# A change to a kernel

A Trainium2 kernel in raw Bass for eight cores. Each change is traced through the code before it is run; then its result is given, and at the end why.

## The inputs

From the reference program:

~~~python
kernel_name = 'mk_recurrent_d1_jaxref_1024_e7d087'
def setup_inputs(seed: int = 0):
    np.random.seed(seed)
    _w = jnp.asarray
    def _L0_attn_setup():
        import jax, jax.numpy as jnp
        import numpy as np
        B, T, V = (4, 4096, 1024)
        NB = 64
        C = 256
        key = jax.random.key(seed)
        ks = jax.random.split(key, 8)
        return {'x': jax.random.normal(ks[0], (B, T, V), dtype=jnp.float32), 'basis': jax.random.normal(ks[1], (V, 2 * NB), dtype=jnp.float32), 'q_coeffs': jax.random.normal(ks[2], (C, 2 * NB), dtype=jnp.float32) * 0.02, 'k_coeffs': jax.random.normal(ks[3], (C, 2 * NB), dtype=jnp.float32) * 0.02, 'v_coeffs': jax.random.normal(ks[4], (C, 2 * NB), dtype=jnp.float32) * 0.02, 'o_coeffs': jax.random.normal(ks[5], (C, 2 * NB), dtype=jnp.float32) * 0.02, 'decay_logit': jnp.float32(3.0), 'out_scale': jnp.float32(0.1)}
    _L0_attn_in = _L0_attn_setup()
    def _L0_ffn_setup():
        import jax, jax.numpy as jnp
        import numpy as np
        B, S, D_MODEL, D_HIDDEN = (4, 2048, 1024, 4096)
        def act_quant(x):
            scale = 127.0 / jnp.clip(jnp.max(jnp.abs(x), axis=-1, keepdims=True), 1e-05)
            return jnp.clip(jnp.round(x * scale), -128, 127) / scale
        def weight_quant(w):
            scale = 1.0 / jnp.clip(jnp.mean(jnp.abs(w)), 1e-05)
            return jnp.clip(jnp.round(w * scale), -1, 1) / scale
        def bit_linear(x, w):
            xq = x + jax.lax.stop_gradient(act_quant(x) - x)
            wq = w + jax.lax.stop_gradient(weight_quant(w) - w)
            return jnp.einsum('bsd,hd->bsh', xq, wq)
        def depthwise_conv1d(x_bcl, w, b):
            y = jax.lax.conv_general_dilated(x_bcl, w, window_strides=(1,), padding=[(1, 1)], dimension_numbers=('NCH', 'OIH', 'NCH'), feature_group_count=x_bcl.shape[1])
            return y + b[None, :, None]
        key = jax.random.key(seed)
        ks = jax.random.split(key, 5)
        lim1 = 1.0 / np.sqrt(D_MODEL)
        lim2 = 1.0 / np.sqrt(D_HIDDEN)
        limc = 1.0 / np.sqrt(3.0)
        return {'x': jax.random.normal(ks[0], (B, S, D_MODEL), dtype=jnp.float32), 'w1': jax.random.uniform(ks[1], (D_HIDDEN, D_MODEL), jnp.float32, -lim1, lim1), 'conv_w': jax.random.uniform(ks[2], (D_HIDDEN, 1, 3), jnp.float32, -limc, limc), 'conv_b': jax.random.uniform(ks[3], (D_HIDDEN,), jnp.float32, -limc, limc), 'w2': jax.random.uniform(ks[4], (D_MODEL, D_HIDDEN), jnp.float32, -lim2, lim2)}
    _L0_ffn_in = _L0_ffn_setup()
    _d = {
        "L0_attn_x": _L0_attn_in["x"],
        "L0_attn_basis": _L0_attn_in["basis"],
        "L0_attn_q_coeffs": _L0_attn_in["q_coeffs"],
        "L0_attn_k_coeffs": _L0_attn_in["k_coeffs"],
        "L0_attn_v_coeffs": _L0_attn_in["v_coeffs"],
        "L0_attn_o_coeffs": _L0_attn_in["o_coeffs"],
        "L0_attn_decay_logit": _L0_attn_in["decay_logit"],
        "L0_attn_out_scale": _L0_attn_in["out_scale"],
        "L0_ffn_w1": _L0_ffn_in["w1"],
        "L0_ffn_conv_w": _L0_ffn_in["conv_w"],
        "L0_ffn_conv_b": _L0_ffn_in["conv_b"],
        "L0_ffn_w2": _L0_ffn_in["w2"],
    }
    _x0 = _d["L0_attn_x"]
    _d["L0_attn_x"] = jax.random.normal(jax.random.fold_in(jax.random.key(seed), 1), (16, 2048, 1024), dtype=_x0.dtype)
    del _x0
    return _d
~~~

## The kernel

This version passes the check below. Parts that the changes do not touch are left out, as marked.

~~~python
import numpy as np
import concourse.bass as bass
import concourse.mybir as mybir
from concourse.bass_utils import run_bass_kernel_spmd
from contextlib import ExitStack
F32 = mybir.dt.float32
BF16 = mybir.dt.bfloat16
F16 = mybir.dt.float16
F8 = mybir.dt.float8e4
I32 = mybir.dt.int32
AF = mybir.ActivationFunctionType
ALU = mybir.AluOpType
AX = mybir.AxisListType
# ... lines 14 to 17 left out
ROWS = NB_BATCH * S_FULL
D = 1024
H = 4096
C = 256
NB = 128
GT = 256
HC = H // 128
DCK = D // 128
HSW = GT + 2
GPB = S_FULL // GT
NG = ROWS // GT
# ... lines 29 to 31 left out
MAGIC = 12582912.0
SEED = float(0x5f3759df)
W1M, SW1, W2M, SW2, LND, DCN, OSC, DVC, DLG, SIG, SE, MSUM = range(12)
VAR, RST, NWT, NMR, MX1, MD1, R1, SCL, MX2, MD2, R2 = range(12, 34, 2)
SCG = 34
# ... lines 37 to 42 left out
def host_consts():
    i = np.arange(128)
    eye = np.eye(128, dtype=np.float32)
    return dict(
        emat=np.maximum(i[:, None] - i[None, :] - 1, 0).astype(np.float32),
        mmat=(i[:, None] > i[None, :]).astype(np.float32),
        eyef=eye,
        onem=np.ones((128, 128), np.float32),
# ... lines 51 to 53 left out
def build_nc():
# ... lines 55 to 57 left out
    for name, shape in [
            ("x", [ROWS, D]), ("basis", [D, NB]), ("basisT", [NB, D]),
            ("qc", [C, NB]), ("kc", [C, NB]), ("vc", [C, NB]),
            ("oc", [C, NB]), ("w1r", [NP, 128, 2048]),
            ("w2r", [NP, 128, 2048]), ("convw", [128, HC * 3]),
            ("convb", [128, HC]), ("dlogit", [1]),
            ("oscale", [1])] + [(k, list(v.shape))
# ... lines 65 to 72 stand in the diff
        return nc.alloc_sbuf_tensor_at("sb_" + name, shape, dtype, offset=offset)
    def sbuf(name, shape, dtype):
        nonlocal top
        size = {F32: 4, I32: 4, BF16: 2, F16: 2, F8: 1}[dtype]
        for s in shape[1:]:
            size *= s
        t = at(name, shape, dtype, top)
        top += (size + 31) // 32 * 32
        return t
    w1q = sbuf("w1q", [128, HC, DCK, 128], F8)
    zone = top
    ring = [sbuf("h%d" % i, [128, HC, HSW], F16) for i in range(3)]
    slot_at = [zone + 16512 * (s // 2) + 8192 * (s % 2) for s in range(6)]
    diag_at = top
    diag = sbuf("diag", [128, HC * 3, 128], F16)
# ... lines 88 to 95 left out
    raw = [at("raw%d" % s, [128, 2048], F32, slot_at[s]) for s in range(14)]
# ... lines 97 to 99 left out
    xqb = sbuf("xqb", [128, 2, D], BF16)
    xqT_at = top
    xqT = [sbuf("xqT%d" % i, [128, DCK, GT], BF16) for i in range(2)]
    basis_f = at("basis_f", [128, DCK, NB], F32, xqT_at)
    basisT_f = at("basisT_f", [128, D], F32, xqT_at + 4096)
    xnT_at = top
    xnT = sbuf("xnT", [128, DCK, GT], BF16)
    coef_f = at("coef_f", [128, 4, 2, NB], F32, xnT_at)
    basis = sbuf("basis", [128, DCK, NB], BF16)
    basisT = sbuf("basisT", [128, D], BF16)
    eyef = sbuf("eyef", [128, 128], F32)
# ... lines 111 to 117 stand in the diff
    mqk = sbuf("mqk", [128, 128], BF16)
    convw = sbuf("convw", [128, HC * 3], F32)
    convb = sbuf("convb", [128, HC], F32)
    cols = sbuf("cols", [128, 40], F32)
    sums = sbuf("sums", [128, 2, 16], F32)
    bst = sbuf("bst", [128, 2, 2, 6], F32)
    mv = sbuf("mv", [128, 2, 2], F32)
    scolb = [sbuf("scolb%d" % i, [128, GT], F32) for i in range(2)]
# ... lines 126 to 132 stand in the diff
    vw = sbuf("vw", [128, 2, 128], BF16)
    xbd = sbuf("xbd", [128, 2, 128], BF16)
# ... lines 135 to 155 stand in the diff
    def col(i, n=1):
        return cols[:, i:i + n]
    def bf(bank):
        return bank[:, 0:512].bitcast(BF16)
    def slot_loads(s, upto):
        order = (PASS1_SLOT + [2, 3] + W2A_SLOT + W2B_SLOT)[:upto]
        return order.count(s)
    N_RE, N_W2A, N_W2B = 16, 18, 34
# ... lines 164 to 168 left out
    def sync_program(y):
        for dst, src in [
                (xin[:, :, :], din["x"][row0(0):row0(0) + GT, :].rearrange(
                    "(a p) d -> p a d", p=128))]:
            y.dma_start(out=dst, in_=src).then_inc(S["xl"], 16)
# ... lines 174 to 186 left out
        for dst, src in consts:
            y.dma_start(out=dst, in_=src,
                        allow_slow_non_contiguous=True).then_inc(S["const"], 16)
# ... lines 190 to 201 left out
        for p in range(-1, NG + 3):
            for m in range(16):
                t = 16 * p + m
                if p == 0 and m == 3:
                    for j in (14, 15):
                        y.wait_ge(S["w1q"], j - 11)
# ... lines 208 to 210 left out
                if 4 <= t < 20:
                    j = t - 4
                    if j < 2:
                        y.wait_ge(S["w1q"], j + 5)
                    else:
                        y.wait_ge(S["ws2"], j - 1)
# ... lines 217 to 219 left out
                if 20 <= t < 36:
                    j = t - 20
                    s = W2B_SLOT[j]
                    if j == 0:
                        y.wait_ge(S["w1q"], 14)
                    elif j < 3:
                        y.wait_ge(S["ws2"], 14 + j)
# ... lines 227 to 229 left out
                    y.dma_start(out=raw[s][:, :], in_=din["w2r"][j]).then_inc(
                        S["raw%d" % s], 16)
                if m in (1, 9) and 0 <= p - 3:
                    i, tl = p - 3, m // 8
                    y.wait_ge(S["fin"], 2 * i + tl + 1)
                    r = row0(i) + tl * 128
                    y.dma_start(out=out_ap[r:r + 128, :],
                                in_=g[:, :]).then_inc(S["st"], 16)
                    if 2 * i + tl + 1 < 2 * NG:
                        load_res(y, 2 * i + tl + 1)
# ... lines 240 to 267 stand in the diff
    def load_x(y, e):
        y.wait_ge(S["xn"], 4 * e)
        y.dma_start(out=xin[:, :, :],
                    in_=din["x"][row0(e):row0(e) + GT, :].rearrange(
                        "(a p) d -> p a d", p=128)).then_inc(S["xl"], 16)
    def load_res(y, k):
        r = row0(k // 2) + (k % 2) * 128
        y.dma_start(out=xres[:, :],
                    in_=din["x"][r:r + 128, :]).then_inc(S["xr"], 16)
    def tensor_program(t):
        t.wait_ge(S["const"], 16 * 16)
        for a, b, o in ((0, 1, 0), (2, 3, 128)):
            for cc in range(2):
                mm = t.matmul(out=psG[:, o:o + 128], lhsT=coef_f[:, a, cc, :],
                              rhs=coef_f[:, b, cc, :], start=(cc == 0),
                              stop=(cc == 1))
        mm.then_inc(S["pcst"], 1)
        t.wait_ge(S["cst"], 1)
        def turn(src, tl, bank, n):
            o = bf(bank)
            for dk in range(DCK):
                mm = t.transpose(out=o[:, dk * 128:(dk + 1) * 128],
                                 in_=src[:, tl, dk * 128:(dk + 1) * 128],
                                 identity=eye_b[:, :])
            mm.then_inc(S["pT"], 1)
        def f1(p, m):
            k = 16 * p + m
            if m == 0:
                t.wait_ge(S["te"], 4 * p + 4)
            if p == 0:
                t.wait_ge(S["w1q"], m + 1)
            if k >= 2:
                t.wait_ge(S["hev"], k - 1)
            for cc in range(2):
                for dk in range(DCK):
                    mm = t.matmul(out=psAB[m % 2][:, cc * 256:(cc + 1) * 256],
                                  lhsT=w1q[:, 2 * m + cc, dk, :],
                                  rhs=xqT[p % 2][:, dk, :],
                                  start=(dk == 0), stop=(dk == DCK - 1))
            mm.then_inc(S["pf1"], 1)
        def cv(i, n):
            if n == 0:
                t.wait_ge(S["rh"], i + 1)
                if i == 2:
                    t.wait_ge(S["re2"], 1)
# ... lines 313 to 319 stand in the diff
                for kk in range(3):
                    mm = t.matmul(out=psCD[n % 2][:, cc * 256:(cc + 1) * 256],
                                  lhsT=diag[:, (2 * n + cc) * 3 + kk, :],
                                  rhs=ring[i % 3][:, 2 * n + cc, kk:kk + GT],
                                  start=(kk == 0), stop=(kk == 2))
            mm.then_inc(S["pcv"], 1)
        def f2(i, k):
            tl, q = k // 8, k % 8
            if tl == 0:
                t.wait_ge(S["hq"], 8 * i + q + 1)
            if q == 0:
                t.wait_ge(S["gate"], 2 * (2 * i + tl))
            for c in range(4 * q, 4 * q + 4):
                for o, bank in ((0, psE), (512, psF)):
                    mm = t.matmul(out=bank[:, 0:512],
                                  lhsT=ring[i % 3][:, c, 1 + tl * 128:
                                                   129 + tl * 128],
                                  rhs=w2q[:, c, o:o + 512],
                                  start=(c == 0), stop=(c == HC - 1))
            mm.then_inc(S["pf2"], 1)
        def sx(i, tl):
            banks = (psH, psG) if tl else (psG, psH)
            t.wait_ge(S["sx"], 2 * (2 * i + tl))
# ... lines 343 to 354 stand in the diff
            e = p + 1
            has_e = 0 <= e < NG
            done = 4 * (p - 3)
            if m in (0, 8) and 0 <= p - 3 < NG:
                sx(p - 3, m // 8)
            if has_e and m == 1:
                t.wait_ge(S["xn"], 4 * e + 2)
# ... lines 362 to 368 stand in the diff
            if has_e and m == 2:
                t.wait_ge(S["xn"], 4 * e + 4)
                if p >= 3:
                    t.wait_ge(S["sx"], done + 2)
# ... lines 373 to 378 stand in the diff
                                  stop=(dk == DCK - 1))
                mm.then_inc(S["pXB"], 1)
            if m == 4 and p == 1:
                t.wait_ge(S["ws2"], 16)
                t.wait_ge(S["te"], 4 * e + 2)
                t.matmul(out=psH[:, 0:16], lhsT=onem[:, :], rhs=sums[:, 1, :],
                         start=True, stop=True).then_inc(S["pm"], 1)
            if m == 4 and 0 <= p - 2 < NG:
                i = p - 2
                t.wait_ge(S["amd"], i + 1)
                if has_e:
                    t.wait_ge(S["te"], 4 * e + 2)
                elif p >= 3:
                    t.wait_ge(S["sx"], done + 2)
                o = psH[:, 0:512].bitcast(F16)
                for tl in range(2):
                    mm = t.transpose(out=o[:, tl * 128:(tl + 1) * 128],
                                     in_=am[:, tl * 128:(tl + 1) * 128],
                                     identity=eye_h[:, :])
# ... lines 398 to 433 stand in the diff
                if not fresh:
                    t.matmul(out=bank[:, 0:128], lhsT=sbf[:, :],
                             rhs=qfT[:, tl * 128:(tl + 1) * 128],
                             start=False, stop=True)
# ... lines 438 to 460 stand in the diff
                if 0 <= p < NG:
                    f1(p, m)
                u = k - 16 - LC
                if 0 <= u < 16 * NG:
                    cv(u // 16, u % 16)
                misc(p, m)
                u = k - 32 - LF
                if 0 <= u < 16 * NG:
                    f2(u // 16, u % 16)
    def vector_program(v):
        n_vs = 0
        def chain(inst):
            nonlocal n_vs
            n_vs += 1
            inst.then_inc(S["vs"], 1)
            v.wait_ge(S["vs"], n_vs)
        def ts(out, in0, s1, s2, op0, op1=None, **kw):
            if op1 is None:
                return v.tensor_scalar(out=out, in0=in0, scalar1=s1, scalar2=s2,
                                       op0=op0, **kw)
            return v.tensor_scalar(out=out, in0=in0, scalar1=s1, scalar2=s2,
                                   op0=op0, op1=op1, **kw)
        v.wait_ge(S["const"], 16 * 16)
# ... lines 484 to 488 left out
        v.wait_ge(S["pcst"], 1)
        v.tensor_copy(out=mqk[:, :], in_=psG[:, 0:128])
        v.tensor_copy(out=wi[:, 0:128], in_=psG[:, 128:256]).then_inc(S["cst"], 1)
        v.wait_ge(S["amsk"], 1)
        v.tensor_tensor(out=dtmask[:, :], in0=dtmask[:, :], in1=mmat[:, :],
                        op=ALU.mult).then_inc(S["cst"], 1)
        v.wait_ge(S["cst"], 2)
        def stats(e, tl):
            v.wait_ge(S["xl"], 16 * (e + 1))
            if tl == 0 and e:
                v.wait_ge(S["nwt"], e)
            for k in range(2):
                inst = v.bn_stats(out=bst[:, tl, k, :],
                                  in_=xin[:, tl, k * 512:(k + 1) * 512])
            chain(inst)
            inst = v.bn_aggr(out=mv[:, tl, :], in_=bst[:, tl, :, :])
# ... lines 505 to 510 left out
            ts(col(RST, 2).bitcast(I32), col(RST, 2).bitcast(I32), -1.0, SEED,
               ALU.mult, ALU.add).then_inc(S["bn"], 1)
        def absmax_x(e, tl):
            v.wait_ge(S["xn"], 4 * e + (1 if tl else 3))
            inst = v.reduce_max(out=col(MX1 + tl), in_=xn32[:, tl, :], axis=AX.X,
                                apply_absolute_value=True)
            if tl == 0:
                chain(inst)
# ... lines 519 to 527 stand in the diff
            chain(ts(xn32[:, tl, :], xn32[:, tl, :], col(R1 + tl), MAGIC,
                     ALU.mult, ALU.add))
            ts(xqb[:, tl, :], xn32[:, tl, :], MAGIC, None,
               ALU.subtract).then_inc(S["xq"], 1)
        def sum_w1(j):
            s = PASS1_SLOT[j]
            v.wait_ge(S["raw%d" % s], 16 * slot_loads(s, j + 1))
            v.reduce_sum(out=sums[:, 0, j:j + 1], in_=raw[s][:, :], axis=AX.X,
                         apply_absolute_value=True).then_inc(S["sum1"], 1)
        def mean_w(w, bank, k):
            v.wait_ge(S["pm"], k)
            chain(v.reduce_sum(out=col(MSUM), in_=bank[:, 0:16], axis=AX.X))
            mslot, sslot = (W2M, SW2) if w else (W1M, SW1)
            chain(ts(col(mslot), col(MSUM), 1.0 / float(D * H), 1e-5,
                     ALU.mult, ALU.max))
            inst = v.reciprocal(out=col(sslot), in_=col(mslot))
            inst.then_inc(S["w2m" if w else "w1m"], 1)
            v.wait_ge(S["w2m" if w else "w1m"], 1)
        def quant_w(w, j):
            if w == 0:
                s = j if j < 14 else j - 12
                dst = w1q[:, 2 * j:2 * j + 2, :, :].rearrange("p a b c -> p (a b c)")
# ... lines 550 to 563 stand in the diff
                v.wait_ge(S["w2q"], 16 if m else 11)
            v.wait_ge(S["pf1"], 16 * p + m + 1)
            v.tensor_tensor(
                out=ring[p % 3][:, 2 * m:2 * m + 2, 1:GT + 1],
                in0=psAB[m % 2][:, 0:512].rearrange("p (a q) -> p a q", a=2),
# ... lines 569 to 608 stand in the diff
                    out=qs[:, :, :], in0=hv,
                    in1=rb.ap().unsqueeze(1).broadcast_to([128, 4, GT]),
                    op=ALU.mult).then_inc(S["qm"], 1)
            else:
                v.wait_ge(S["qm"], 8 * i + k + 1)
                ts(hv, qs[:, :, :], MAGIC, MAGIC, ALU.add,
                   ALU.subtract).then_inc(S["hq"], 1)
        def attention_q(e):
            v.wait_ge(S["v1e"], 3 * e + 3)
            v.tensor_tensor(
                out=qfT[:, :].rearrange("p (a q) -> p a q", a=2),
                in0=psG[:, 0:256].rearrange("p (a q) -> p a q", a=2),
                in1=qrow.ap().unsqueeze(1).broadcast_to([128, 2, 128]),
                op=ALU.mult).then_inc(S["qf"], 1)
        def attention_mask(e):
# ... lines 624 to 635 stand in the diff
            if first(e) and tl == 1:
                inst = v.tensor_copy(out=s32[:, :], in_=bank[:, 128:256])
            else:
                inst = v.scalar_tensor_tensor(
                    out=s32[:, :], in0=s32[:, :], scalar=col(DCN),
                    in1=bank[:, 128:256], op0=ALU.mult, op1=ALU.add)
            inst.then_inc(S["su"], 1)
        def final(i, tl, hh):
            k = 2 * i + tl
            bank = (psG, psH)[hh ^ tl]
            gs = g[:, hh * 512:(hh + 1) * 512]
            v.wait_ge(S["gate"], 2 * k + hh + 1)
            v.wait_ge(S["ps"], 2 * k + hh + 1)
            v.tensor_tensor(out=gs, in0=gs, in1=bank[:, 0:512],
                            op=ALU.mult).then_inc(S["sx"], 1)
        def add_res(i, tl):
            k = 2 * i + tl
            v.wait_ge(S["xr"], 16 * (k + 1))
            v.wait_ge(S["sx"], 2 * k + 2)
            v.tensor_tensor(out=g[:, :], in0=g[:, :], in1=xres[:, :],
                            op=ALU.add).then_inc(S["fin"], 1)
        for p in phases:
            e = p + 1
            has_e = 0 <= e < NG
            has_a = 0 <= p + 2 < NG
            for m in range(16):
# ... lines 662 to 697 left out
                if has_e:
                    if m == 1:
                        absmax_x(e, 1)
                    if m == 2:
                        absmax_x(e, 0)
                        if p >= 0:
                            scale_col(e)
# ... lines 705 to 717 stand in the diff
                    scale_col(0)
    def scalar_program(s):
        def copy(out, in_, **kw):
            return s.activation(out=out, in_=in_, func=AF.Identity, **kw)
        s.wait_ge(S["const"], 16 * 16)
        s.activation(out=col(SIG), in_=col(DLG), func=AF.Sigmoid).then_inc(
            S["acol"], 1)
        s.wait_ge(S["acol"], 1)
        s.activation(out=col(LND), in_=col(SIG), func=AF.Ln).then_inc(S["acol"], 1)
        s.wait_ge(S["acol"], 2)
# ... lines 728 to 730 left out
        s.activation(out=dtmask[:, :], in_=dtmask[:, :], func=AF.Exp,
                     scale=col(LND)).then_inc(S["amsk"], 1)
        s.wait_ge(S["amsk"], 1)
        def norm(e, tl, b16):
            if tl == 1 and not b16:
                s.wait_ge(S["nwt"], e + 1)
                s.wait_ge(S["xl"], 16 * (e + 1))
                if e:
                    s.wait_ge(S["xq"], 2 * e)
                    s.wait_ge(S["pT"], 4 * (e - 1) + 2)
            dst = xnb if b16 else xn32
            copy(dst[:, tl, :], xin[:, tl, :], bias=col(NMR + tl),
                 scale=col(RST + tl)).then_inc(S["xn"], 1)
        def scale_w(w, j):
            if w == 0:
                sl = j if j < 14 else j - 12
                if j >= 14:
                    s.wait_ge(S["raw%d" % sl], 16 * slot_loads(sl, N_RE + j - 13))
                else:
                    s.wait_ge(S["raw%d" % sl], 16 * slot_loads(sl, N_RE))
                s.wait_ge(S["w1m"], 1)
            else:
                sl = W2B_SLOT[j]
                s.wait_ge(S["raw%d" % sl], 16 * slot_loads(sl, N_W2B + j + 1))
                s.wait_ge(S["w2m"], 1)
            copy(raw[sl][:, :], raw[sl][:, :],
                 scale=col(SW2 if w else SW1)).then_inc(
                     S["w2s" if w else "w1s"], 1)
        def sum_w2(j):
            sl = W2A_SLOT[j]
            s.wait_ge(S["raw%d" % sl], 16 * slot_loads(sl, N_W2A + j + 1))
            s.activation(out=raw[sl][:, :], in_=raw[sl][:, :], func=AF.Abs,
                         accum_out=sums[:, 1, j:j + 1]).then_inc(S["ws2"], 1)
        def silu(i, n):
            if n == 0:
                s.wait_ge(S["rh"], min(i + 2, NG))
            s.wait_ge(S["pcv"], 16 * i + n + 1)
            for cc in range(2):
                inst = s.activation(
                    out=ring[i % 3][:, 2 * n + cc, 1:GT + 1],
# ... lines 771 to 780 stand in the diff
                s.activation(out=g[:, hh * 512:(hh + 1) * 512],
                             in_=bank[:, 0:512], func=AF.Silu,
                             scale=col(SCG + 2 * (i % 2) + tl)).then_inc(
                                 S["gate"], 1)
        def turned(e, k):
            tl = 1 - k % 2
# ... lines 787 to 839 stand in the diff
        n_g = 0
        def newton(e):
            gp.wait_ge(S["bn"], e + 1)
            if e:
                gp.wait_ge(S["xn"], 4 * e)
            for _ in range(3):
                step(gp.tensor_tensor(out=col(NWT, 2), in0=col(RST, 2),
                                      in1=col(RST, 2), op=ALU.mult))
# ... lines 848 to 856 left out
            gp.tensor_scalar(out=col(NMR, 2), in0=col(NMR, 2), scalar1=-1.0,
                             scalar2=None, op0=ALU.mult).then_inc(S["nwt"], 1)
        def step(inst):
            nonlocal n_g
            n_g += 1
            inst.then_inc(S["ng"], 1)
            gp.wait_ge(S["ng"], n_g)
        def right_edge(i):
            if first(i):
                if i:
                    gp.wait_ge(S["hev"], 16 * i)
                gp.memset(ring[i % 3][:, :, GT + 1], 0.0).then_inc(S["rh"], 1)
            else:
                gp.wait_ge(S["hev"], 16 * i)
                gp.tensor_copy(out=edge[:, :] if i == 2 else
                               ring[i % 3][:, :, GT + 1],
                               in_=ring[(i - 1) % 3][:, :, 1]).then_inc(S["rh"], 1)
        def left_edge(i, b):
            cs = slice(4 * b, 4 * b + 4)
            if last(i):
                gp.memset(ring[i % 3][:, cs, 0], 0.0).then_inc(S["lh"], 1)
            else:
                gp.wait_ge(S["hev"], 16 * (i + 1) + 2 * b + 2)
                gp.tensor_copy(out=ring[i % 3][:, cs, 0],
                               in_=ring[(i + 1) % 3][:, cs, GT]).then_inc(S["lh"], 1)
        gp.wait_ge(S["cst"], 2)
        for p in phases:
            for m in range(16):
                if m == 0 and 0 <= p < NG and p != 0:
                    right_edge(p)
# ... lines 887 to 899 stand in the diff
                    newton(p + 2)
                if p == 2 and m == 8:
                    gp.wait_ge(S["w2q"], 16)
                    gp.wait_ge(S["rh"], 3)
                    gp.tensor_copy(out=ring[2][:, :, GT + 1],
                                   in_=edge[:, :]).then_inc(S["re2"], 1)
# ... lines 906 to 913 left out
def kernel(L0_attn_x, L0_attn_basis, L0_attn_q_coeffs, L0_attn_k_coeffs,
# ... lines 915 to 923 left out
    com = dict(
# ... lines 925 to 930 left out
        convw=f32(f32(L0_ffn_conv_w).reshape(HC, 128, 3).transpose(
# ... lines 932 to 946 left out
    return np.concatenate(outs, axis=0)
~~~

## The check

Each version is built for the chip and then run in the instruction-level simulator with its race detector on. The run must end, and the outputs must be finite and agree with the reference within bounds. A version can fail by a data race, a semaphore race, a deadlock, NaN or inf, wrong values, a read of memory that it has not written, or a refusal by the build. The simulator fills memory that was never written with NaN and refuses most reads of bytes that still belong to an earlier tile. The race detector takes semaphore waits and drains, with what follows from them, as order. Queue order serves between TensorE's matmuls and transposes, except in the row-tile case below; on another engine it does not order a compute instruction's write after an earlier compute instruction's read, whatever the distance. It also counts as data races, when nothing orders them, two engines on one PSUM bank and 32-partition quadrant, reads included; two matmuls from different row tiles of one tiling mode into one bank and quadrant; and two Pool instructions in which different Q7 cores both read or both write the same 16 partitions, the cores being counted from each operand's start partition. A wait on an engine's compute instruction covers its earlier compute instructions. Most reads of SBUF or PSUM bytes last written under another tensor's name are refused, padding included.

## Change 1, to the kernel above

~~~diff
--- before.py
+++ after.py
@@ -65,8 +65,6 @@
                                 for k, v in host_consts().items()]:
         din[name] = nc.dram_tensor(name, shape, F32, kind="ExternalInput").ap()
     out_ap = nc.dram_tensor("out", [ROWS, D], F32, kind="ExternalOutput").ap()
-    scolD = nc.dram_tensor("scolD", [2, GT], F32, kind="Internal").ap()
-    rD = nc.dram_tensor("rD", [2, GT], F32, kind="Internal").ap()
     ctx = ExitStack()
     top = (nc.sbuf_base + 31) // 32 * 32
     def at(name, shape, dtype, offset):
@@ -111,7 +109,6 @@
     eye_b = sbuf("eye_b", [128, 128], BF16)
     eye_h = sbuf("eye_h", [128, 128], F16)
     onem = sbuf("onem", [128, 128], F32)
-    mmat = sbuf("mmat", [128, 128], F32)
     dtmask = sbuf("dtmask", [128, 128], F32)
     qrow = sbuf("qrow", [128, 128], F32)
     wi = sbuf("wi", [128, 256], BF16)
@@ -126,7 +123,11 @@
     rb = sbuf("rb", [128, GT], F32)
     edge = sbuf("edge", [128, HC], F16)
     am = sbuf("am", [128, GT], F16)
-    amt = sbuf("amt", [128, GT], F16)
+    absb = sbuf("absb", [128, 4, GT], F16)
+    acc_at = top
+    acc = sbuf("acc", [128, 4, GT], F16)
+    mmat = at("mmat", [128, 128], F32, acc_at)
+    dg = sbuf("dg", [128, 2, 128], F32)
     xbT = sbuf("xbT", [128, GT], BF16)
     qmT = sbuf("qmT", [128, GT], BF16)
     qfT = sbuf("qfT", [128, GT], BF16)
@@ -135,21 +136,22 @@
     at_sb = sbuf("at", [128, 2, 128], BF16)
     s32 = sbuf("s32", [128, 128], F32)
     sbf = sbuf("sbf", [128, 128], BF16)
-    uT = [sbuf("uT%d" % i, [128, 2, 128], BF16) for i in range(5)]
+    uT = [sbuf("uT%d" % i, [128, 2, 128], BF16) for i in range(4)]
     assert top <= nc.sbuf_usable_end, top
+    print("top",top,nc.sbuf_usable_end)
     ps = {k: ctx.enter_context(nc.psum_tensor("ps" + k, [128, 512], F32))
           for k in "ABCDEFGH"}
     psAB = [ps["A"], ps["B"]]
     psCD = [ps["C"], ps["D"]]
     psE, psF, psG, psH = ps["E"], ps["F"], ps["G"], ps["H"]
-    names = ["const", "xl", "xr", "st", "scw", "sbc", "rw", "rbc",
+    names = ["const", "xl", "xr", "st",
              "vs", "cst", "sum1", "w1m", "w1q", "w2m", "w2q", "bn", "xq",
-             "scol", "hev", "amd", "r2", "qm", "hq", "qf", "att", "su", "sx",
-             "fin", "amr",
-             "pcst", "pm", "pf1", "pcv", "pf2", "pT", "pXB", "pAM", "pV1",
-             "pV0", "pU", "ps",
-             "acol", "amsk", "w1s", "ws2", "w2s", "xn", "te", "xbe", "v1e",
-             "v0e", "ue", "sb", "sil", "gate",
+             "dgs", "hev", "amd", "dgr", "qm", "hq", "qf", "att", "su", "sx",
+             "fin", "acc",
+             "pcst", "pm", "pf1", "pcv", "pf2", "pT", "pXB", "pSB", "pAM",
+             "pRB", "pV1", "pV0", "pU", "ps",
+             "acol", "amsk", "w1s", "ws2", "w2s", "xn", "te", "xbe", "scb", "rbe",
+             "abs", "v1e", "v0e", "ue", "sb", "sil", "gate",
              "nwt", "ng", "dg", "lh", "rh", "re2"]
     names += ["raw%d" % s for s in range(14)]
     S = {n: ctx.enter_context(nc.semaphore("s_" + n)) for n in names}
@@ -240,28 +242,6 @@
                 if p == 2 and m == 10:
                     y.wait_ge(S["w2q"], 16)
                     load_res(y, 0)
-                e = p + 1
-                if 0 <= e < NG and m == (3 if p >= 0 else 15):
-                    y.wait_ge(S["scol"], e + 1)
-                    y.dma_start(out=scolD[e % 2].rearrange("(t p) -> p t", p=128),
-                                in_=col(SCL, 2),
-                                allow_slow_non_contiguous=True).then_inc(
-                                    S["scw"], 16)
-                    y.wait_ge(S["scw"], 16 * (e + 1))
-                    y.dma_start(out=scolb[e % 2][:, :],
-                                in_=scolD[e % 2].partition_broadcast(128)
-                                ).then_inc(S["sbc"], 16)
-                i = p - 2
-                if 0 <= i < NG and m == 5:
-                    y.wait_ge(S["r2"], i + 1)
-                    y.dma_start(out=rD[i % 2].rearrange("(t p) -> p t", p=128),
-                                in_=col(R2, 2),
-                                allow_slow_non_contiguous=True).then_inc(
-                                    S["rw"], 16)
-                    y.wait_ge(S["rw"], 16 * (i + 1))
-                    y.dma_start(out=rb[:, :],
-                                in_=rD[i % 2].partition_broadcast(128)
-                                ).then_inc(S["rbc"], 16)
                 if p >= 0 and m == 14 and p + 3 < NG:
                     load_x(y, p + 3)
         y.wait_ge(S["st"], 16 * 2 * NG)
@@ -313,7 +293,7 @@
             if n % 2 == 0:
                 t.wait_ge(S["lh"], 8 * i + n // 2 + 1)
             if i == 0:
-                t.wait_ge(S["dg"], 2 * n + 2)
+                t.wait_ge(S["dg"], n // 2 + 1)
             if 16 * i + n >= 2:
                 t.wait_ge(S["sil"], 16 * i + n - 1)
             for cc in range(2):
@@ -343,12 +323,11 @@
             if tl == 0:
                 t.wait_ge(S["te"], min(4 * (i + 3) + 4, 4 * NG))
             else:
-                t.wait_ge(S["ue"], min(2 * (i + 4) + 1, 2 * NG))
-                t.wait_ge(S["su"], min(2 * (i + 4) + 1, 2 * NG))
+                t.wait_ge(S["rbe"], min(i + 2, NG))
+                t.wait_ge(S["v0e"], min(2 * (i + 4) + 2, 2 * NG))
                 t.wait_ge(S["att"], min(i + 5, NG))
-                t.wait_ge(S["amr"], min(i + 2, NG))
             for hh in range(2):
-                t.matmul(out=banks[hh][:, 0:512], lhsT=uT[i % 5][:, tl, :],
+                t.matmul(out=banks[hh][:, 0:512], lhsT=uT[i % 4][:, tl, :],
                          rhs=basisT[:, hh * 512:(hh + 1) * 512],
                          start=True, stop=True).then_inc(S["ps"], 1)
         def misc(p, m):
@@ -362,7 +341,7 @@
                 if e:
                     t.wait_ge(S["te"], 4 * e)
                 if p == 0:
-                    t.wait_ge(S["w1m"], 1)
+                    t.wait_ge(S["scb"], 1)
                 if p >= 3:
                     t.wait_ge(S["sx"], done + 1)
                 turn(xnb, 1, psG, 0)
@@ -373,6 +352,11 @@
                 turn(xnb, 0, psH, 1)
             if has_e and m == 3:
                 t.wait_ge(S["te"], 4 * e + 2)
+                if e:
+                    t.wait_ge(S["dgs"], e + 1)
+                    t.matmul(out=psG[:, 256:512], lhsT=onem[:, :],
+                             rhs=dg[:, :, :], start=True,
+                             stop=True).then_inc(S["pSB"], 1)
                 for dk in range(DCK):
                     mm = t.matmul(out=psG[:, 0:256], lhsT=basis[:, dk, :],
                                   rhs=xnT[:, dk, :], start=(dk == 0),
@@ -398,36 +382,42 @@
                 mm.then_inc(S["pAM"], 1)
             if has_e and m == 5:
                 t.wait_ge(S["xbe"], e + 1)
+                if e:
+                    t.wait_ge(S["scb"], e + 1)
                 t.matmul(out=psG[:, 0:256], lhsT=mqk[:, :], rhs=xbT[:, :],
                          start=True, stop=True)
                 t.matmul(out=psG[:, 256:512], lhsT=xbT[:, 128:256], rhs=wi[:, :],
                          start=True, stop=True).then_inc(S["pV1"], 1)
-            if has_e and m == 6:
+            if m == 6 and 0 <= p - 2 < NG:
+                t.wait_ge(S["dgr"], p - 1)
+                t.matmul(out=psH[:, 0:256], lhsT=onem[:, :], rhs=dg[:, :, :],
+                         start=True, stop=True).then_inc(S["pRB"], 1)
+            if has_e and m == 7:
                 t.wait_ge(S["v1e"], 3 * e + 3)
-                if p == 1:
-                    t.wait_ge(S["w2m"], 1)
-                if p >= 2:
-                    t.wait_ge(S["amr"], p - 1)
-                t.matmul(out=psH[:, 0:256], lhsT=xbT[:, 0:128], rhs=wi[:, :],
+                t.wait_ge(S["qf"], e + 1)
+                t.matmul(out=psG[:, 0:256], lhsT=xbT[:, 0:128], rhs=wi[:, :],
                          start=True, stop=True)
                 for tl in range(2):
-                    mm = t.matmul(out=psH[:, 256 + tl * 128:384 + tl * 128],
+                    mm = t.matmul(out=psG[:, 256 + tl * 128:384 + tl * 128],
                                   lhsT=xbT[:, tl * 128:(tl + 1) * 128],
                                   rhs=qmT[:, tl * 128:(tl + 1) * 128],
                                   start=True, stop=True)
                 mm.then_inc(S["pV0"], 1)
-            if has_e and m in (7, 9):
-                tl = 1 if m == 7 else 0
-                bank = psG if tl else psH
+            if has_e and m in (9, 11):
+                tl = 1 if m == 9 else 0
+                bank = psH if tl else psG
                 t.wait_ge(S["att"], e + 1)
-                t.wait_ge(S["qf"], e + 1)
                 t.wait_ge(S["v0e"], 2 * e + 2)
                 if tl == 0:
                     t.wait_ge(S["sb"], 2 * e + 1)
-                    if p >= 3:
-                        t.wait_ge(S["sx"], done + 3)
                 elif e:
                     t.wait_ge(S["sb"], 2 * e)
+                if p == 1:
+                    t.wait_ge(S["w2m"], 1)
+                if p == 2:
+                    t.wait_ge(S["rbe"], 1)
+                if p >= 3:
+                    t.wait_ge(S["sx"], done + (3 if tl else 4))
                 fresh = first(e) and tl == 1
                 mm = t.matmul(out=bank[:, 0:128], lhsT=vw[:, tl, :],
                               rhs=at_sb[:, tl, :], start=True, stop=fresh)
@@ -438,23 +428,24 @@
                 t.matmul(out=bank[:, 128:256], lhsT=xbd[:, tl, :],
                          rhs=vw[:, tl, :], start=True,
                          stop=True).then_inc(S["pU"], 1)
-            if has_e and m == 10:
+            if has_e and m == 12:
                 t.wait_ge(S["xq"], 2 * e + 1)
                 t.wait_ge(S["ue"], 2 * e + 1)
                 t.wait_ge(S["su"], 2 * e + 1)
-                if p >= 3:
-                    t.wait_ge(S["sx"], done + 4)
-                turn(xqb, 1, psG, 2)
-            if has_e and m == 11:
+                turn(xqb, 1, psH, 2)
+            if has_e and m == 13:
                 t.wait_ge(S["xq"], 2 * e + 2)
                 t.wait_ge(S["ue"], 2 * e + 2)
                 t.wait_ge(S["su"], 2 * e + 2)
-                turn(xqb, 0, psH, 3)
+                turn(xqb, 0, psG, 3)
             if p == -1 and m == 15:
                 t.wait_ge(S["sum1"], 16)
-                t.wait_ge(S["te"], 3)
+                t.wait_ge(S["te"], 4)
                 t.matmul(out=psG[:, 0:16], lhsT=onem[:, :], rhs=sums[:, 0, :],
                          start=True, stop=True).then_inc(S["pm"], 1)
+                t.wait_ge(S["dgs"], 1)
+                t.matmul(out=psG[:, 256:512], lhsT=onem[:, :], rhs=dg[:, :, :],
+                         start=True, stop=True).then_inc(S["pSB"], 1)
         for p in phases:
             for m in range(16):
                 k = 16 * p + m
@@ -519,9 +510,19 @@
                 chain(ts(col(MD1, 2), col(MX1, 2), 1e-5, 1.0 / 127.0,
                          ALU.max, ALU.mult))
                 chain(v.reciprocal(out=col(R1, 2), in_=col(MD1, 2)))
+        def spread(c):
+            return v.tensor_tensor(
+                out=dg[:, :, :],
+                in0=eyef.ap().unsqueeze(1).broadcast_to([128, 2, 128]),
+                in1=col(c, 2).unsqueeze(2).broadcast_to([128, 2, 128]),
+                op=ALU.mult)
         def scale_col(e):
-            ts(col(SCL, 2), col(MD1, 2), col(W1M), None,
-               ALU.mult).then_inc(S["scol"], 1)
+            chain(ts(col(SCL, 2), col(MD1, 2), col(W1M), None, ALU.mult))
+            if e >= 3:
+                v.wait_ge(S["pRB"], min(e - 2, NG))
+            elif e:
+                v.wait_ge(S["pSB"], e)
+            spread(SCL).then_inc(S["dgs"], 1)
         def quant_x(e, tl):
             if e:
                 v.wait_ge(S["pT"], 4 * e)
@@ -550,14 +551,24 @@
             else:
                 s = W2B_SLOT[j]
                 dst = w2q[:, 2 * j:2 * j + 2, :].rearrange("p a b -> p (a b)")
-            v.wait_ge(S["w2s" if w else "w1s"], j + 1)
+            if w == 0 and j % 2:
+                v.wait_ge(S["raw%d" % s], 16 * slot_loads(
+                    s, N_RE + j - 13 if j >= 14 else N_RE))
+                chain(ts(raw[s][:, :], raw[s][:, :], col(SW1), MAGIC,
+                         ALU.mult, ALU.add))
+                chain(ts(raw[s][:, :], raw[s][:, :], MAGIC - 1.0, MAGIC + 1.0,
+                         ALU.max, ALU.min))
+                ts(dst, raw[s][:, :], MAGIC, None, ALU.subtract,
+                   saturate=False).then_inc(S["w1q"], 1)
+                return
+            v.wait_ge(S["w2s" if w else "w1s"], j + 1 if w else j // 2 + 1)
             chain(ts(raw[s][:, :], raw[s][:, :], MAGIC, MAGIC - 1.0,
                      ALU.add, ALU.max))
             ts(dst, raw[s][:, :], MAGIC + 1.0, MAGIC, ALU.min, ALU.subtract,
                saturate=False).then_inc(S["w2q" if w else "w1q"], 1)
         def evict(p, m):
             if m == 0:
-                v.wait_ge(S["sbc"], 16 * (p + 1))
+                v.wait_ge(S["scb"], p + 1)
             if p >= 3:
                 v.wait_ge(S["pf2"], 16 * (p - 3) + 8 + m // 2 + 1)
             if p == 2 and m in (0, 7):
@@ -569,40 +580,41 @@
                 in1=scolb[p % 2].ap().unsqueeze(1).broadcast_to([128, 2, GT]),
                 op=ALU.mult).then_inc(S["hev"], 1)
         def absmax_h(i, b):
-            v.wait_ge(S["sil"], 16 * i + 2 * b + 2)
-            src = ring[i % 3][:, 4 * b:4 * b + 4, 1:GT + 1].rearrange(
-                "p c t -> p t c")
-            if b == 0 and i:
-                v.wait_ge(S["pAM"], i)
-            chain(v.tensor_reduce(out=(amt if b else am)[:, :], in_=src, axis=AX.X,
-                                  op=ALU.max, apply_absolute_value=True))
-            if b:
-                inst = v.tensor_tensor(out=am[:, :], in0=am[:, :], in1=amt[:, :],
-                                       op=ALU.max)
-                if b == 7:
-                    inst.then_inc(S["amd"], 1)
-                else:
-                    chain(inst)
+            if b == 0:
+                return
+            v.wait_ge(S["abs"], 8 * i + b + 1)
+            v.tensor_tensor(out=acc[:, :, :], in0=acc[:, :, :],
+                            in1=absb[:, :, :], op=ALU.max).then_inc(S["acc"], 1)
+            v.wait_ge(S["acc"], 7 * i + b)
+            if b == 7:
+                chain(v.tensor_tensor(out=acc[:, 0:2, :], in0=acc[:, 0:2, :],
+                                      in1=acc[:, 2:4, :], op=ALU.max))
+                if i:
+                    v.wait_ge(S["pAM"], i)
+                v.tensor_tensor(out=am[:, :], in0=acc[:, 0, :], in1=acc[:, 1, :],
+                                op=ALU.max).then_inc(S["amd"], 1)
+                v.wait_ge(S["amd"], i + 1)
         def row_scale(i):
             v.wait_ge(S["pAM"], i + 1)
-            inst = v.tensor_reduce(
+            chain(v.tensor_reduce(
                 out=col(MX2, 2),
                 in_=psH[:, 0:128].bitcast(F16).rearrange("p (a q) -> p a q", a=2),
-                axis=AX.X, op=ALU.max)
-            inst.then_inc(S["amr"], 1)
-            v.wait_ge(S["amr"], i + 1)
+                axis=AX.X, op=ALU.max))
             chain(ts(col(MD2, 2), col(MX2, 2), 1e-5, 1.0 / 127.0,
                      ALU.max, ALU.mult))
-            v.reciprocal(out=col(R2, 2), in_=col(MD2, 2)).then_inc(S["r2"], 1)
+            chain(v.reciprocal(out=col(R2, 2), in_=col(MD2, 2)))
             if i >= 2:
                 v.wait_ge(S["gate"], 4 * (i - 1))
-            chain(ts(col(SCG + 2 * (i % 2), 2), col(MD2, 2), col(W2M), None,
-                     ALU.mult))
+            ts(col(SCG + 2 * (i % 2), 2), col(MD2, 2), col(W2M), None, ALU.mult)
+            v.wait_ge(S["pSB"], min(i + 4, NG))
+            if i + 4 > NG:
+                v.wait_ge(S["pRB"], i)
+            spread(R2).then_inc(S["dgr"], 1)
         def quant_h(i, k, half):
             hv = ring[i % 3][:, 4 * k:4 * k + 4, 1:GT + 1]
             if half == 0:
                 if k == 0:
-                    v.wait_ge(S["rbc"], 16 * (i + 1))
+                    v.wait_ge(S["rbe"], i + 1)
                 if 8 * i + k:
                     v.wait_ge(S["hq"], 8 * i + k)
                 v.tensor_tensor(
@@ -624,12 +636,12 @@
             v.wait_ge(S["v0e"], 2 * e + 2)
             v.tensor_tensor(
                 out=at_sb[:, :, :],
-                in0=psH[:, 256:512].rearrange("p (a q) -> p a q", a=2),
+                in0=psG[:, 256:512].rearrange("p (a q) -> p a q", a=2),
                 in1=dtmask.ap().unsqueeze(1).broadcast_to([128, 2, 128]),
                 op=ALU.mult).then_inc(S["att"], 1)
         def state(e, tl):
             k = 2 * e + (0 if tl else 1)
-            bank = psG if tl else psH
+            bank = psH if tl else psG
             v.wait_ge(S["pU"], k + 1)
             if k:
                 v.wait_ge(S["sb"], k)
@@ -705,13 +717,14 @@
                     if m == 4:
                         quant_x(e, 1)
                     if m == 5:
+                        quant_x(e, 0)
+                    if m == 6:
                         attention_q(e)
-                    if m == 6:
-                        quant_x(e, 0)
+                    if m == 7:
                         attention_mask(e)
-                    if m == 7:
+                    if m == 9:
                         state(e, 1)
-                    if m == 9:
+                    if m == 11:
                         state(e, 0)
                 if p == -1 and m == 15:
                     mean_w(0, psG, 1)
@@ -771,10 +784,28 @@
                     in_=psCD[n % 2][:, cc * 256:(cc + 1) * 256], func=AF.Silu,
                     bias=convb[:, 2 * n + cc:2 * n + cc + 1])
             inst.then_inc(S["sil"], 1)
+        def magnitudes(i, b):
+            if b >= 2:
+                s.wait_ge(S["acc"], 7 * i + b - 1)
+            elif i:
+                s.wait_ge(S["amd"], i)
+            s.wait_ge(S["sil"], 16 * i + 2 * b + 2)
+            s.activation(out=(absb if b else acc)[:, :, :],
+                         in_=ring[i % 3][:, 4 * b:4 * b + 4, 1:GT + 1],
+                         func=AF.Abs).then_inc(S["abs"], 1)
+        def row_out(dst, src, ready, e, done):
+            s.wait_ge(S[ready], e + 1)
+            copy(dst[:, :], src).then_inc(S[done], 1)
+        def state_out(e, tl):
+            n = 2 * e + (0 if tl else 1)
+            s.wait_ge(S["su"], n + 1)
+            copy(uT[e % 4][:, tl, :],
+                 (psH if tl else psG)[:, 0:128]).then_inc(S["ue"], 1)
+            copy(sbf[:, :], s32[:, :]).then_inc(S["sb"], 1)
         def gates(i, tl):
             k = 2 * i + tl
             s.wait_ge(S["pf2"], 16 * i + 8 * tl + 8)
-            s.wait_ge(S["r2"], i + 1)
+            s.wait_ge(S["dgr"], i + 1)
             if k:
                 s.wait_ge(S["st"], 16 * k)
             for hh, bank in enumerate((psE, psF)):
@@ -787,53 +818,57 @@
             dst = xqT[e % 2] if k >= 2 else xnT
             s.wait_ge(S["pT"], 4 * e + k + 1)
             copy(dst[:, :, tl * 128:(tl + 1) * 128],
-                 bf(psH if k % 2 else psG).rearrange("p (a q) -> p a q", a=DCK)
+                 bf(psH if k in (1, 2) else psG).rearrange("p (a q) -> p a q", a=DCK)
                  ).then_inc(S["te"], 1)
         for p in phases:
             e = p + 1
             has_e = 0 <= e < NG
             for m in range(16):
                 k = 16 * p + m
-                if p == 0:
+                if p == 0 and m % 2 == 0:
                     if m == 0:
                         scale_w(0, 0)
-                    if m < 15:
-                        scale_w(0, m + 1)
+                    if m < 14:
+                        scale_w(0, m + 2)
                 if 0 <= k - 5 < 16:
                     sum_w2(k - 5)
                 if 0 <= k - 22 < 16:
                     scale_w(1, k - 22)
                 if m in (0, 8) and 0 <= p - 3 < NG:
                     gates(p - 3, m // 8)
+                if has_e and m in (10, 12):
+                    state_out(e, 1 if m == 10 else 0)
                 u = k - 16 - LC
                 if 0 <= u < 16 * NG:
                     silu(u // 16, u % 16)
+                    if u % 2:
+                        magnitudes(u // 16, u % 16 // 2)
                 if has_e:
                     if m in (1, 2):
                         turned(e, m - 1)
                     if m == 3:
                         s.wait_ge(S["pXB"], e + 1)
                         copy(xbT[:, :], psG[:, 0:256]).then_inc(S["xbe"], 1)
+                        if e:
+                            row_out(scolb[e % 2], psG[:, 256:512], "pSB", e, "scb")
                     if m == 5:
                         s.wait_ge(S["pV1"], e + 1)
                         copy(qmT[:, :], psG[:, 0:256]).then_inc(S["v1e"], 1)
                         copy(vw[:, 1, :], psG[:, 256:384]).then_inc(S["v1e"], 1)
                         copy(xbd[:, 1, :], psG[:, 384:512],
                              scale=col(DVC)).then_inc(S["v1e"], 1)
-                    if m == 6:
+                if m == 6 and 0 <= p - 2 < NG:
+                    row_out(rb, psH[:, 0:256], "pRB", p - 2, "rbe")
+                if has_e:
+                    if m == 7:
                         s.wait_ge(S["pV0"], e + 1)
-                        copy(vw[:, 0, :], psH[:, 0:128]).then_inc(S["v0e"], 1)
-                        copy(xbd[:, 0, :], psH[:, 128:256],
+                        copy(vw[:, 0, :], psG[:, 0:128]).then_inc(S["v0e"], 1)
+                        copy(xbd[:, 0, :], psG[:, 128:256],
                              scale=col(DVC)).then_inc(S["v0e"], 1)
-                    if m in (7, 9):
-                        tl = 1 if m == 7 else 0
-                        n = 2 * e + (0 if tl else 1)
-                        s.wait_ge(S["su"], n + 1)
-                        copy(uT[e % 5][:, tl, :],
-                             (psG if tl else psH)[:, 0:128]).then_inc(S["ue"], 1)
-                        copy(sbf[:, :], s32[:, :]).then_inc(S["sb"], 1)
-                    if m in (10, 11):
-                        turned(e, m - 8)
+                    if m in (12, 13):
+                        turned(e, m - 10)
+                if p == -1 and m == 15:
+                    row_out(scolb[0], psG[:, 256:512], "pSB", 0, "scb")
                 if 0 <= p + 2 < NG and 10 <= m < 14:
                     norm(p + 2, 1 - (m - 10) // 2, (m - 10) % 2 == 1)
     def gpsimd_program(gp):
@@ -887,13 +922,13 @@
                 if p == 0 and m == 12:
                     right_edge(0)
                     gp.wait_ge(S["w1q"], 9)
-                    for c in range(HC):
-                        for kk in range(3):
-                            inst = gp.tensor_scalar(
-                                out=diag[:, 3 * c + kk, :], in0=eye_h[:, :],
-                                scalar1=convw[:, 3 * c + kk:3 * c + kk + 1],
-                                scalar2=None, op0=ALU.mult)
-                        inst.then_inc(S["dg"], 1)
+                    for b in range(8):
+                        gp.tensor_tensor(
+                            out=diag[:, 12 * b:12 * b + 12, :],
+                            in0=eyef.ap().unsqueeze(1).broadcast_to([128, 12, 128]),
+                            in1=convw[:, 12 * b:12 * b + 12].unsqueeze(2
+                                ).broadcast_to([128, 12, 128]),
+                            op=ALU.mult).then_inc(S["dg"], 1)
                 if 1 <= p <= NG and m % 2 == 1:
                     left_edge(p - 1, m // 2)
                 if m == 4 and 0 <= p + 2 < NG:
~~~

### Trace

1. Hunks in order.
- DRAM scratch `scolD` and `rD` removed.
- `mmat` moved to alias `acc`. `amt` dropped; `absb`, `acc`, `dg` added; `uT` goes from 5 to 4.
- Semaphores: `scw,sbc,rw,rbc,scol,r2,amr` out; `dgs,dgr,acc,pSB,pRB,scb,rbe,abs` in.
- Sync: both broadcast round trips removed.
- Tensor: `cv` waits `dg` by fours; `sx` waits `rbe`, `v0e`; m=3 adds a ones matmul into psG 256:512 (`pSB`); m=6 adds one into psH 0:256 (`pRB`); the second attention matmuls move to m=7 in psG; state work moves to m=9/11 and turns to m=12/13 with banks swapped; p=-1 m=15 adds a `pSB` matmul.
- Vector: `spread` writes `dg`; `scale_col`, `row_scale`, odd `quant_w`, `absmax_h`, and the bank and m choices change.
- Scalar: `magnitudes`, `row_out`, `state_out`, even-only `scale_w`.
- Pool: `diag` built in 8 pieces.

2. Space. Added per partition: `absb` 4·256·2 = 2048, `acc` 2048, `dg` 2·128·4 = 1024, in all 5120. Removed: `mmat` 512, `amt` 512, one `uT` 512, in all 1536. Growth is 3584 bytes. The total cannot be formed because sizes in the allocation list are left out, so `assert top <= nc.sbuf_usable_end` is not decided here.

3. Does `acc` over `mmat` clash? `mmat` is read by the vector product that increments `cst` to 2. The first `acc` write is `magnitudes(0, 0)`, after `sil` 2. That needs `pcv`, which needs `dg`, incremented by Pool after `gp.wait_ge(S["cst"], 2)`. The write covers all 4·256 fp16, or 2048 bytes, under the name `acc`, so no stale name is read. Closed.

4. `absb` and `acc` hand-over. b=0 writes `acc` and, for i>0, waits `amd` i. b=1 writes `absb`, last read at b=7 of i-1, which precedes `amd` i. For b=2, `acc` ≥ 7i+1 means the b=1 max is done. b=7 waits 7i+6. The vector max at b waits `abs` 8i+b+1, covering b=0 also. The loops balance: 7 `acc` and 8 `abs` increments per i.

5. Weights. `scale_w(0, j)` now runs for j = 0, 2, ..., 14, and even j waits `w1s` ≥ j//2+1, so j=14 waits 8 of 8. Odd j waits the raw load itself and multiplies by `col(SW1)` on the vector engine. For j=15 the slot is 3 and the load count is `N_RE + 2`, the same argument the scalar version used. `w1q` still rises once per j. `dg` has 8 increments, and `cv` n=15 waits 15//2+1 = 8.

6. Start, p=-1 m=15. Tensor waits `sum1` 16 and `te` 4, then `pm`. Vector `mean_w` reads psG 0:16, then `scale_col(0)` with e=0 takes neither branch and increments `dgs` to 1. Tensor waits `dgs` 1 and issues the matmul into psG 256:512, so the bank is not being read by vector then. `pSB` becomes 1; scalar copies `scolb[0]` and `scb` becomes 1. At p=0 m=1, `t.wait_ge(S["scb"], 1)` guards psG. No circularity here.

7. psG at m=3..7. The scale matmul and the XB matmuls go in after `te` 4e+2. Scalar copies `xbT` then `scolb`; m=5 waits `xbe` e+1 and `scb` e+1 before overwriting. `attention_q` reads psG after `v1e` 3e+3, so not beside the scalar copies. m=7 waits `v1e` and `qf`. `attention_mask` waits `v0e`. m=11 into psG waits `att` and `v0e`. In psH at m=4, 6 and 9, the waits include `te`, `dgr` and, at p=2, `rbe` 1. These pairs are ordered.

8. `dg` is one buffer with two users. Which reader must each writer wait for? The writers are `scale_col(e)` (`dgs`) and `row_scale(i)` (`dgr`); the readers are the matmuls of `pSB` and `pRB`.
- e=1 (p=0, m=2): waits `pSB` ≥ 1, met at p=-1. `dgs` becomes 2, tensor m=3 waits `dgs` 2, and `pSB` becomes 2.
- e=2 (p=1): waits `pSB` ≥ 2, met. `dgs` 3, `pSB` 3.
- e=3 (p=2, m=2): the branch is `if e >= 3: v.wait_ge(S["pRB"], min(e - 2, NG))`, so `pRB` ≥ 1.

9. Can `pRB` reach 1 before that? Its only increment is tensor `if m == 6 and 0 <= p - 2 < NG`, first at p=2, m=6, behind `t.wait_ge(S["dgr"], p - 1)`, that is `dgr` ≥ 1. Earlier in the same tensor stream, p=2 m=3 has `t.wait_ge(S["dgs"], e + 1)` with e=3, so `dgs` ≥ 4. The fourth `dgs` increment is the `spread(SCL).then_inc(S["dgs"], 1)` of `scale_col(3)`, after the `pRB` wait. Tensor stops at m=3, vector at m=2.

10. Could the left-out vector lines place `row_scale(0)` ahead of `scale_col(3)` and escape? `row_scale(0)` itself holds `v.wait_ge(S["pSB"], min(i + 4, NG))`, which is `pSB` ≥ 4. `pSB` 4 is the matmul of e=3, behind `dgs` 4. So the chain is `scale_col(3)` → `pRB` 1 → `dgr` 1 → `pSB` 4 → `dgs` 4 → `scale_col(3)`, whatever the call position. The inputs are 16·2048 rows over eight cores, 4096 rows in groups of 256, giving an NG of 16, so `min` does not lower either value.

11. Is the threshold perhaps meant for another e? In phase p the row scale is i = p-2 = e-3, issued after the scale column of the same phase: it depends on `pAM` from m=4. The preceding one in time is i = e-4, whose `pRB` count is e-3. The code asks for e-2, the count of the one still to come. For e=4 it would ask 2 with only 1 possible, so the error is uniform and not a first-trip accident. No other instruction increments `pRB`, `dgs`, `dgr` or `pSB`.

12. Other places, briefly. `eyef` fp32 and `convw` into fp16 `diag` on Pool stay in SBUF, so PSUM is not touched; the Trainium skill's PSUM page bars Pool only from PSUM. The transposes at m=12 wait `ue` and `su` 2e+1, at m=13 `ue` and `su` 2e+2. `SCG` is written before `spread`, and `gates` waits `dgr`, which covers it. The unchained `SCG` write has no later vector reader.

13. Weighing. Races looked for in phases -1 to 1 close on named waits. The SBUF total is a small open risk. The closed cycle of step 10 does not depend on timing and is met at p=2, before any output row is stored, since stores begin at p=3. The forecast is that tensor, vector and then the other engines stall for ever in phase 2.

Verdict before the run: it deadlocks (chance of passing: 3 in 100).

### Result

The version deadlocked.

~~~text
DeadlockException: Deadlock detected!
simulate(): machine quiescent with 5 timeline(s) still parked — deadlock:
  Core 0: PE waits for DVE, DVE waits for PE.
  Core 0: PE is stuck at I-1372 (EventSemaphore, just before kernel.py:357): s_dgs (Sem113) is 3 and must be >= 4. DVE I-10832 (TensorTensor, kernel.py:514) would add 1, but comes 1 instruction after I-10831, where DVE is stuck; 12 more instructions would add to it.
  Core 0: DVE is stuck at I-10831 (EventSemaphore, just before kernel.py:514): s_pRB (Sem134) is 0 and must be >= 1. PE I-1464 (Matmult, kernel.py:393) would add 1, but comes 92 instructions after I-1372, where PE is stuck; 15 more instructions would add to it.
  Core 0: ACT is stuck at I-13780 (EventSemaphore, just before kernel.py:734): s_pXB (Sem131) is 3 and must be >= 4. PE I-1381 (Matmult, kernel.py:361) would add 1, but comes 9 instructions after I-1372, where PE is stuck; 12 more instructions would add to it.
  Core 0: SP is stuck at I-225 (EventSemaphore, just before kernel.py:232): s_w2q (Sem110) is 13 and must be >= 14. DVE I-10836 (TensorScalarPtr, kernel.py:472) would add 1, but comes 5 instructions after I-10831, where DVE is stuck; 2 more instructions would add to it.
  Core 0: PL is stuck at I-15635 (EventSemaphore, just before kernel.py:915): s_hev (Sem114) is 35 and must be >= 36. DVE I-10838 (TensorTensor, kernel.py:577) would add 1, but comes 7 instructions after I-10831, where DVE is stuck; 220 more instructions would add to it.
~~~

## Trying a fix

Steps 8 to 11 found this fault: PE is stuck on s_dgs 3 of 4 at phase 2, m == 3, and DVE on s_pRB 0 of 1 in `scale_col(3)`. ACT, SP and PL wait behind them. The repair must await the preceding reader of `dg`: `pSB` 3 for e=3, `pRB` e-3 from e=4.

~~~diff
--- before.py
+++ after.py
@@ -519,6 +519,6 @@
         def scale_col(e):
             chain(ts(col(SCL, 2), col(MD1, 2), col(W1M), None, ALU.mult))
-            if e >= 3:
-                v.wait_ge(S["pRB"], min(e - 2, NG))
+            if e >= 4:
+                v.wait_ge(S["pRB"], e - 3)
             elif e:
                 v.wait_ge(S["pSB"], e)
~~~

For e=3 the `elif` asks `pSB` 3, reached in phase 1. For e >= 4 the count e-3 is reached at m == 6 of the preceding phase, and covers the earlier `pSB` matmul too. `row_scale` already awaits this phase's scale matmul, so `dg` alternates safely. No memory is added. What remains is whatever phase 2 hid: the left-out vector lines place `row_scale`, `absmax_h` and `final` among the new bank waits, so a second fault is possible but less likely. Chance of passing: 77 in 100.

The patched version passed the check.

The run confirms that the patched version ends, race-free and with right values in the simulator; it was not run on a chip. The patch cures the fault: each `scale_col` waits for the last earlier reader of `dg` and for nothing later, so neither overlap nor any part of the change is given up. The forecast guessed at left-out lines when it placed the vector calls; no second fault showed.

## Why change 1 failed

The rule comes from the code: two in-order streams must not each wait for an increment that stands behind the other's wait. A writer of a shared buffer needs to be ordered after the reader already issued, directly or through other waits, not after one still to come. Before the change there was no buffer `dg` (only a semaphore of that name, which counts `diag`): the two scales went through separate DRAM scratch, `scolD` and `rD`, with separate counts. A chip would hang too, since the cycle depends on no timing (not run).

The trace in hindsight. The forecast was right. Steps 8 to 10 decided it: they found the wait at e=3, its sole producer and the wait that stands before that producer. Step 11 gave the right threshold, `e-3`, which is the one the patch uses.

Step 2 left the space sum undecided because allocation lines are left out; the run shows that this version was built. Step 10 worked around the left-out vector lines by showing that `row_scale(0)` also waits for `pSB` ≥ 4. The orders closed in steps 3 to 7 agree with the patched version, which passed: of the lines they rest on it changes only the branch in `scale_col`, and e=0 still takes neither arm.

To carry over. When one buffer comes to be shared by two producers with separate completion counts, list writes and reads in issue order and check that each write is ordered after the reads before it, directly or through other waits, and that no wait in front of a write needs an increment which itself stands behind that write.
